# A change to a kernel

A Trainium2 kernel in raw Bass. Each change is traced through the code before it is run; then its result is given, and at the end why.

## The inputs

From the reference program:

~~~python
kernel_name = 'mk_xattn_ffn_d1_seqx_r8_4cc2b4'
~~~

The reference program's inputs, by name, type and shape:

~~~text
x: float32 [64, 128, 128]
ctx_1024: float32 [64, 77, 128]
L0_xattn_W_ih: float32 [512, 256]
L0_xattn_W_hh: float32 [512, 128]
L0_xattn_b_ih: float32 [512]
L0_xattn_b_hh: float32 [512]
L0_xattn_Wq: float32 [128, 128]
L0_xattn_Wout: float32 [128, 256]
L0_xattn_b_out: float32 [128]
L0_ffn_gate_w: float32 [8, 128]
L0_ffn_gate_b: float32 [8]
L0_ffn_expert_w: float32 [8, 128, 128]
L0_ffn_expert_b: float32 [8, 128]
~~~

## The kernel

This version passes the check below.

~~~python
from contextlib import ExitStack
import numpy as np
import concourse.bass as bass
from concourse import mybir
ALU = mybir.AluOpType
ACT = mybir.ActivationFunctionType
AX_X = mybir.AxisListType.X
F32 = mybir.dt.float32
BF16 = mybir.dt.bfloat16
B, T, D, S, E = 64, 128, 128, 77, 8
H = D
EPS = 1e-5
G = 2
NB = B // G
NC = NB // 2
J = 4
R = NB // J
NP = R // 2
PAIRS = B // 2
SA = 64
SB = S - SA
PC = 2 * S
TC = 2 * SB
PAD = (R - 2) * NC
U = 2
STEPS2 = T // U
TURNS = T * G
BIG = -1e30
FG = 4
FTILES = B // FG
FV = FG - 1
C_ID = 0
C_SEL = C_ID + 128
C_SEL2 = C_SEL + NB
C_FOLD = C_SEL2 + NB
C_MASK = C_FOLD + B
C_OWN = C_MASK + 2
C_PAR = C_OWN + 2 * NB
C_BIG = C_PAR + R
C_ONE = C_BIG + PC
C_ALL = C_ONE + NB
SLOT = (1, 2, 3, 0)
WEIGHT_FACTORS = (0.5, 0.5, 1.0, 0.5, 0.5, 0.5, 1.0, 0.5, 0.25, 0.25, 0.5, 0.25)
def constants():
    c = np.zeros((128, C_ALL), np.float32)
    c[:, C_ID:C_ID + 128] = np.eye(128)
    for pair in range(NC):
        for half in range(2):
            row = 32 * (pair // NP) + 2 * (pair % NP) + half
            c[row, C_SEL + half * NC + pair] = 1
            c[row, C_SEL2 + 2 * pair + half] = 1
    for r in range(128):
        c[r, C_FOLD + r % B] = 1.0 / T
    c[32:, C_MASK + 0] = -1
    c[64:, C_MASK + 1] = -1
    c[:, C_OWN:C_OWN + NB] = 1
    for i in range(NP):
        for j in range(J):
            first = C_OWN + NB + R * j + 2 * i
            c[32 * i:32 * i + TC, first:first + 2] = 1
    for parity in range(2):
        c[parity, C_PAR + parity:C_PAR + R:2] = 1
    for col in range(PC):
        half = col // SA if col < 2 * SA else (col - 2 * SA) // SB
        c[1 - half, C_BIG + col] = BIG
    c[[0, 32, 64], C_ONE:C_ONE + NB] = 1
    return c
def xattn_moe(nc, x_tbd, ctx_dup, w_gates, b_ih, b_hh, w_q, w_out, b_out,
              gate_w, gate_b, expert_w, expert_b, consts, out):
    x_tb = x_tbd.rearrange("t b d -> (t b) d")
    with ExitStack() as ctx:
        def sb(name, shape, dt):
            return ctx.enter_context(nc.sbuf_tensor(name, shape, dt))
        def sem(name):
            return ctx.enter_context(nc.semaphore(name))
        cst = sb("cst", [128, C_ALL], F32)
        ident = cst[:, C_ID:C_ID + 128]
        sel = cst[:, C_SEL:C_SEL + NB]
        sel2 = cst[:, C_SEL2:C_SEL2 + NB]
        fold = cst[:, C_FOLD:C_FOLD + B]
        own = cst[:, C_OWN:C_OWN + 2 * NB]
        def mask(n):
            return cst[:, C_MASK + n:C_MASK + n + 1]
        ctx_attn = sb("ctx_attn", [128, B * 128], F32)
        ctxT = ctx_attn[:, :].rearrange("p (b s) -> p b s", b=B)
        attn_all = ctx_attn[:, :].rearrange("p (t b) -> p t b", t=T)
        keys = sb("keys", [128, PAIRS, PC], F32)
        vals = sb("vals", [128, PAIRS, 128], F32)
        tails = sb("tails", [128, G * J, 128], F32)
        ctx_tails = sb("ctx_tails", [128, PAIRS, 2, SB], F32)
        zT = sb("zT", [128, B, T], F32)
        wf = sb("wf", [128, 13, 128], F32)
        wg = sb("wg", [128, 3, J, 4, 32], F32)
        wh = sb("wh", [128, 128], F32)
        wq = sb("wq", [128, H], F32)
        wo = sb("wo", [128, 128], F32)
        bi = sb("bi", [128, 4, 128], F32)
        bh = sb("bh", [128, 4, 128], F32)
        bhi = sb("bhi", [128, 4, 128], BF16)
        b3 = sb("b3", [128, J, 4, 32], BF16)
        ones = sb("ones", [128, NB], BF16)
        par = sb("par", [128, R], BF16)
        big = sb("big", [128, PC], BF16)
        onesf = sb("onesf", [B, 128], F32)
        bo = sb("bo", [128, 1], F32)
        ew = sb("ew", [128, E, 128], F32)
        eb = sb("eb", [128, E], F32)
        gw = sb("gw", [128, E], F32)
        gb = sb("gb", [B, E], F32)
        tg = [sb(f"tg{g}", [128, 5, 32], F32) for g in range(G)]
        c2 = [tg[g][:, 4, :] for g in range(G)]
        terms = [sb(f"terms{g}", [128, 2, 32], F32) for g in range(G)]
        tc = [sb(f"tc{g}", [128, 32], F32) for g in range(G)]
        h2 = [sb(f"h2_{g}", [128, 32], F32) for g in range(G)]
        hT = [sb(f"hT{g}", [128, PAD + NB], F32) for g in range(G)]
        neg_max = [sb(f"neg_max{g}", [128, 1], F32) for g in range(G)]
        expo = [sb(f"expo{g}", [128, PC], F32) for g in range(G)]
        den = [sb(f"den{g}", [128, 1], F32) for g in range(G)]
        rden = [sb(f"rden{g}", [128, 1], F32) for g in range(G)]
        aw = [sb(f"aw{g}", [128, PAD + 2 * NB], F32) for g in range(G)]
        vs = [sb(f"vs{g}", [128, 128], F32) for g in range(G)]
        xa = sb("xa", [128, D], F32)
        xb = sb("xb", [128, D], F32)
        st1 = sb("st1", [128, 6], F32)
        st2 = sb("st2", [128, 6], F32)
        mv1 = sb("mv1", [128, 2], F32)
        mv2 = sb("mv2", [128, 2], F32)
        ve1 = sb("ve1", [128, 1], F32)
        ve2 = sb("ve2", [128, 1], F32)
        rs1 = sb("rs1", [128, 1], F32)
        rs2 = sb("rs2", [128, 1], F32)
        mhalf = sb("mhalf", [128, 1], F32)
        xn = sb("xn", [128, D], F32)
        xT = [sb(f"xT{n}", [128, U * B], F32) for n in range(2)]
        y = sb("y", [128, D], F32)
        z = sb("z", [128, D], F32)
        zsum = sb("zsum", [128, D], F32)
        pooled = sb("pooled", [128, B], F32)
        lg = sb("lg", [B, E], F32)
        top = sb("top", [B, 8], F32)
        ntop = sb("ntop", [B, 1], F32)
        keep = sb("keep", [B, E], F32)
        ge = sb("ge", [B, E], F32)
        gk = sb("gk", [B, E], F32)
        gs = sb("gs", [B, 1], F32)
        gr = sb("gr", [B, 1], F32)
        gd = sb("gd", [B, B, E], F32)
        gates = sb("gates", [128, B, E], F32)
        gl = sb("gl", [128, 4, T], F32)
        tile_gates = sb("tile_gates", [128, 2, FG, E], F32)
        gated = sb("gated", [128, 2, T], F32)
        acc = sb("acc", [128, 2, FG, T], F32)
        xo = sb("xo", [128, 2, FG, D], F32)
        res = sb("res", [128, 2, FG, D], F32)
        bank = [ctx.enter_context(nc.psum_tensor(f"bank{n}", [128, 512], F32)) for n in range(8)]
        ps_gates = [bank[g][:, 0:128] for g in range(G)]
        ps_atT = [bank[g][:, 128:128 + NB] for g in range(G)]
        ps_row = [bank[2 + g][:, 0:PC] for g in range(G)]
        ps_a = [bank[2 + g][:, 256:256 + 2 * NB] for g in range(G)]
        ps_val = [bank[4 + g][:, 0:128] for g in range(G)]
        ps_xT = bank[6][:, 0:128]
        ps_y = bank[7][:, 0:128]
        ps_zT = bank[7][:, 128:256]
        s_kw = sem("kv_weights_loaded")
        s_bw = sem("biases_loaded")
        s_w = sem("weights_loaded")
        s_ctx = [sem(f"context_loaded{n}") for n in range(4)]
        s_ew = sem("expert_weights_loaded")
        s_ms = sem("memsets_done")
        s_pm = sem("pool_memsets_done")
        s_ws = sem("weights_scaled")
        s_b = sem("bias_chain")
        s_ct2 = sem("context_tails_packed")
        s_kp = sem("key_products")
        s_kc = sem("keys_copied")
        s_vp = sem("value_products")
        s_vc = sem("values_copied")
        s_gates = sem("gates_ready")
        s_tg = sem("gates_tanh")
        s_ct = sem("c_terms")
        s_c = sem("c_ready")
        s_tc = sem("c_tanh")
        s_h = sem("h_ready")
        s_hT = sem("h_transposed")
        s_sc = sem("scores_ready")
        s_mx = sem("neg_max_ready")
        s_ex = sem("exp_ready")
        s_rd = sem("rden_ready")
        s_eT = sem("exp_transposed")
        s_a = sem("weights_placed")
        s_vl = sem("values_ready")
        s_vs = sem("values_scaled")
        s_aT = sem("attn_transposed")
        s_at = sem("attn_ready")
        s_xa = sem("xa_loaded")
        s_x1 = sem("ln1_stats")
        s_x2 = sem("ln1_mean_var")
        s_xv = sem("ln1_var_eps")
        s_xs = sem("ln1_rstd")
        s_xn = sem("ln1_ready")
        s_xT = sem("ln1_transposed")
        s_xc = sem("ln1_copied")
        s_xb = sem("xb_loaded")
        s_yT = sem("attn_pair_transposed")
        s_y = sem("y_ready")
        s_y1 = sem("ln2_stats")
        s_y2 = sem("ln2_mean_var")
        s_yv = sem("ln2_var_eps")
        s_ys = sem("ln2_rstd")
        s_z = sem("z_ready")
        s_zs = sem("z_summed")
        s_zT = sem("z_transposed")
        s_zc = sem("z_stored")
        s_gt = sem("gating_tensor")
        s_gv = sem("gating_vector")
        s_gv2 = sem("gating_vector_chain")
        s_ga = sem("gating_scalar")
        s_fc = sem("tile_gates_ready")
        s_fp = sem("expert_products")
        s_fg = sem("expert_gelu_vector")
        s_fh = sem("expert_gelu_pool")
        s_fv = sem("expert_added_vector")
        s_fm = sem("expert_gated_pool")
        s_fx = sem("expert_added_pool")
        s_fT = sem("tile_transposed")
        s_fr = sem("tile_result")
        s_xo = [sem(f"residual_loaded{n}") for n in range(2)]
        s_out = [sem(f"tile_stored{n}") for n in range(2)]
        block = ctx.enter_context(nc.Block())
        def pair_of(columns, c, i):
            first = PAD + c - 2 * i * NC
            return columns[:, first:first + (2 * i + 1) * NC + 1:NC]
        def pairs_of(g, c, n, first, count):
            return ctxT[:, g * NB:(g + 1) * NB, first:first + count]\
                .rearrange("p (f c) s -> p c f s", f=2)[:, c:c + n, :, :]
        def turns():
            for k in range(TURNS):
                yield k, k // G, k % G
        @block.sync
        def _(sp):
            sp.dma_start(wo[:, :], w_out).then_inc(s_kw, 16)
            sp.dma_start(wq[:, :], w_q).then_inc(s_kw, 16)
            sp.dma_start(cst[:, :], consts).then_inc(s_kw, 16)
            for n in range(4):
                part = slice(n * B // 4, (n + 1) * B // 4)
                sp.dma_start(ctxT[:, part, :], ctx_dup[:, part, :]).then_inc(s_ctx[n], 16)
            sp.dma_start(xb[:, :], x_tb[0:128, :]).then_inc(s_xb, 16)
            sp.dma_start(ew[:, :, :], expert_w).then_inc(s_ew, 16)
            sp.dma_start(eb[:, :], expert_b).then_inc(s_ew, 16)
            sp.dma_start(gw[:, :], gate_w).then_inc(s_ew, 16)
            sp.dma_start(gb[:, :], gate_b).then_inc(s_ew, 16)
            for n in range(1, STEPS2 + 1):
                if n < STEPS2:
                    sp.wait_ge(s_xn, n)
                    sp.dma_start(xa[:, :], x_tb[n * 128:(n + 1) * 128, :]).then_inc(s_xa, 16)
                if n >= 2:
                    sp.wait_ge(s_y, n - 1)
                    sp.dma_start(xb[:, :], x_tb[(n - 1) * 128:n * 128, :]).then_inc(s_xb, 16)
            def load_x(tile):
                sp.dma_start(xo[:, tile % 2, :, :], x_tbd[:, tile * FG:(tile + 1) * FG, :])\
                    .then_inc(s_xo[tile % 2], 16)
            for tile in range(2):
                load_x(tile)
            for tile in range(FTILES):
                sp.wait_ge(s_fr, tile + 1)
                sp.dma_start(out[:, tile * FG:(tile + 1) * FG, :], res[:, tile % 2, :, :])\
                    .then_inc(s_out[tile % 2], 16)
                sp.wait_ge(s_out[tile % 2], 16 * (tile // 2 + 1))
                if tile + 2 < FTILES:
                    load_x(tile + 2)
        @block.gpsimd
        def _(pool):
            pool.memset(mhalf[:, :], -0.5).then_inc(s_pm, 1)
            pool.memset(zsum[:, :], 0.0).then_inc(s_zs, 1)
            pool.wait_ge(s_pm, 1)
            def pack_tails(g):
                for n in range(2):
                    pool.wait_ge(s_ctx[2 * g + n], 16)
                pool.tensor_copy(ctx_tails[:, g * NC:(g + 1) * NC, :, :], pairs_of(g, 0, NC, SA, SB)).then_inc(s_ct2, 1)
            def rstd1(n):
                pool.wait_ge(s_x2, n + 1)
                pool.tensor_scalar(ve1[:, :], mv1[:, 1:2], EPS, None, ALU.add).then_inc(s_xv, 1)
                pool.wait_ge(s_xv, n + 1)
                pool.tensor_tensor(rs1[:, :], ve1[:, :], mhalf[:, :], ALU.pow).then_inc(s_xs, 1)
            def rstd2(n):
                pool.wait_ge(s_y2, n + 1)
                pool.tensor_scalar(ve2[:, :], mv2[:, 1:2], EPS, None, ALU.add).then_inc(s_yv, 1)
                pool.wait_ge(s_yv, n + 1)
                pool.tensor_tensor(rs2[:, :], ve2[:, :], mhalf[:, :], ALU.pow).then_inc(s_ys, 1)
                pool.wait_ge(s_z, n + 1)
                pool.wait_ge(s_zs, n + 1)
                pool.tensor_tensor(zsum[:, :], zsum[:, :], z[:, :], ALU.add).then_inc(s_zs, 1)
            rstd1(0)
            for g in range(G):
                pack_tails(g)
            rstd1(1)
            for n in range(STEPS2):
                if n + 2 < STEPS2:
                    rstd1(n + 2)
                rstd2(n)
            pool.wait_ge(s_gv, 5)
            for n in range(FTILES):
                for e in range(E):
                    k = n * E + e
                    if e == 0:
                        pool.wait_ge(s_fc, n + 1)
                    pool.wait_ge(s_fh, k + 1)
                    if k >= 2:
                        pool.wait_ge(s_fx, k - 1)
                    pool.tensor_tensor(gated[:, e % 2, :], gl[:, k % 4, :],
                                       tile_gates[:, n % 2, FV, e:e + 1].to_broadcast([128, T]), ALU.mult)\
                        .then_inc(s_fm, 1)
                    if e == 0 and n >= 2:
                        pool.wait_ge(s_fT, n - 1)
                    pool.wait_ge(s_fm, k + 1)
                    if k >= 1:
                        pool.wait_ge(s_fx, k)
                    before = attn_all[:, :, n * FG + FV] if e == 0 else acc[:, n % 2, FV, :]
                    pool.tensor_tensor(acc[:, n % 2, FV, :], gated[:, e % 2, :], before, ALU.add)\
                        .then_inc(s_fx, 1)
        @block.scalar
        def _(act):
            act.dma_start(xa[:, :], x_tb[0:128, :]).then_inc(s_xa, 16)
            act.dma_start(bi[:, :, :], b_ih).then_inc(s_bw, 16)
            act.dma_start(bh[:, :, :], b_hh).then_inc(s_bw, 16)
            act.dma_start(bo[:, :], b_out).then_inc(s_bw, 16)
            act.dma_start(wf[:, :, :], w_gates).then_inc(s_w, 16)
            def copy_xT(n):
                act.wait_ge(s_xT, n + 1)
                act.copy(xT[n % 2][:, :], ps_xT).then_inc(s_xc, 1)
            def store_z(n):
                act.wait_ge(s_zT, n + 1)
                act.copy(zT[:, :, n * U:(n + 1) * U].rearrange("p b u -> p u b"),
                         ps_zT.rearrange("p (u b) -> p u b", u=U)).then_inc(s_zc, 1)
            copy_xT(0)
            for n in range(10):
                act.wait_ge(s_kp, n + 1)
                if n < 8:
                    to, part = keys[:, 4 * n:4 * n + 4, 0:2 * SA], bank[n % 2][:, :]
                    part = part.rearrange("p (q c) -> p q c", q=4)
                else:
                    to = keys[:, 16 * (n - 8):16 * (n - 7), 2 * SA:]
                    part = bank[n % 2][:, 0:NC * TC].rearrange("p (q c) -> p q c", q=16)
                act.activation(to, part, ACT.Copy, scale=0.5).then_inc(s_kc, 1)
            def exps(k, g):
                act.wait_ge(s_mx, k + 1)
                act.activation(expo[g][:, :], ps_row[g], ACT.Exp, bias=neg_max[g][:, 0:1],
                               accum_out=den[g][:, :]).then_inc(s_ex, 1)
            def gates_tanh(k, g):
                act.wait_ge(s_gates, k + 1)
                act.activation(tg[g][:, 0:4, :].rearrange("p m h -> p (m h)"), ps_gates[g], ACT.Tanh)\
                    .then_inc(s_tg, 1)
            def c_tanh(k, g):
                act.wait_ge(s_c, k + 1)
                act.activation(tc[g][:, :], c2[g], ACT.Tanh, scale=0.5).then_inc(s_tc, 1)
            def attn(k, t, g):
                act.wait_ge(s_aT, k + 1)
                act.activation(attn_all[:, t, g * NB:(g + 1) * NB], ps_atT[g], ACT.Tanh, bias=bo[:, 0:1])\
                    .then_inc(s_at, 1)
            act.wait_ge(s_bw, 48)
            for k, t, g in turns():
                if k >= 1:
                    exps(k - 1, (k - 1) % G)
                gates_tanh(k, g)
                c_tanh(k, g)
                if k >= 1:
                    attn(k - 1, (k - 1) // G, (k - 1) % G)
                if k % 4 == 1 and k // 4 + 1 < STEPS2:
                    copy_xT(k // 4 + 1)
                if k % 4 == 0 and k >= 8:
                    store_z(k // 4 - 2)
            exps(TURNS - 1, G - 1)
            attn(TURNS - 1, T - 1, G - 1)
            store_z(STEPS2 - 2)
            store_z(STEPS2 - 1)
            act.wait_ge(s_gv, 3)
            act.activation(ge[:, :], lg[:, :], ACT.Exp, bias=ntop[:, 0:1]).then_inc(s_ga, 1)
            for n in range(FTILES):
                for e in range(E):
                    k = n * E + e
                    act.wait_ge(s_fp, k + 1)
                    for_vector, for_pool = bank[k % 4][:, 0:FV * T], bank[k % 4][:, FV * T:]
                    if k >= 4:
                        act.wait_ge(s_fm, k - 3)
                    act.activation(gl[:, k % 4, :], for_pool, ACT.Gelu, bias=eb[:, e:e + 1]).then_inc(s_fh, 1)
                    act.activation(for_vector, for_vector, ACT.Gelu, bias=eb[:, e:e + 1]).then_inc(s_fg, 1)
        @block.vector
        def _(dve):
            dve.memset(onesf[:, :], 1.0)
            for g in range(G):
                dve.memset(c2[g], 0.0)
                dve.memset(hT[g][:, :], 0.0)
                dve.memset(aw[g][:, :], 0.0)
                dve.memset(bank[2 + g][:, :], 0.0).then_inc(s_ms, 1)
            dve.wait_ge(s_kw, 48)
            dve.tensor_copy(par[:, :], cst[:, C_PAR:C_PAR + R])
            dve.tensor_copy(big[:, :], cst[:, C_BIG:C_BIG + PC])
            dve.tensor_copy(ones[:, :], cst[:, C_ONE:C_ONE + NB]).then_inc(s_ms, 1)
            def ln1_stats(n):
                dve.wait_ge(s_xa, 16 * (n + 1))
                dve.bn_stats(st1[:, :], xa[:, :]).then_inc(s_x1, 1)
            def ln1_mean_var(n):
                dve.wait_ge(s_x1, n + 1)
                dve.bn_aggr(mv1[:, :], st1[:, :]).then_inc(s_x2, 1)
            def ln1_apply(n):
                dve.wait_ge(s_xs, n + 1)
                if n >= 1:
                    dve.wait_ge(s_xT, n)
                dve.tensor_scalar(xn[:, :], xa[:, :], mv1[:, 0:1], rs1[:, 0:1], ALU.subtract, ALU.mult)\
                    .then_inc(s_xn, 1)
            ln1_stats(0)
            ln1_mean_var(0)
            ln1_apply(0)
            dve.wait_ge(s_w, 16)
            for blk in range(12):
                dve.tensor_scalar(wg[:, blk // 4, :, SLOT[blk % 4], :], wf[:, blk, :].rearrange("p (q h) -> p q h", q=J),
                                  WEIGHT_FACTORS[blk], None, ALU.mult)
            dve.tensor_scalar(wh[:, :], wf[:, 12, :], 0.5, None, ALU.mult).then_inc(s_ws, 1)
            dve.wait_ge(s_bw, 48)
            dve.tensor_tensor(bi[:, :, :], bi[:, :, :], bh[:, :, :], ALU.add).then_inc(s_b, 1)
            dve.wait_ge(s_b, 1)
            for m in (0, 1, 3):
                dve.tensor_scalar(bi[:, m, :], bi[:, m, :], 0.5, None, ALU.mult).then_inc(s_b, 1)
            dve.wait_ge(s_b, 4)
            dve.tensor_copy(bhi[:, :, :], bi[:, :, :]).then_inc(s_b, 1)
            dve.wait_ge(s_b, 5)
            dve.scalar_tensor_tensor(out=bh[:, :, :], in0=bhi[:, :, :], scalar=mask(0), in1=bi[:, :, :],
                                     op0=ALU.mult, op1=ALU.add).then_inc(s_b, 1)
            dve.wait_ge(s_b, 6)
            dve.tensor_copy(bhi[:, :, :], bh[:, :, :]).then_inc(s_b, 1)
            dve.wait_ge(s_b, 7)
            for m in range(4):
                dve.scalar_tensor_tensor(
                    out=b3[:, :, SLOT[m], :], in0=bhi[:, m, :].rearrange("p (q h) -> p q h", q=J), scalar=mask(1),
                    in1=bh[:, m, :].rearrange("p (q h) -> p q h", q=J), op0=ALU.mult, op1=ALU.add)\
                    .then_inc(s_ws, 1)
            ln1_stats(1)
            ln1_mean_var(1)
            for n in range(10):
                dve.wait_ge(s_vp, n + 1)
                if n < 8:
                    dve.tensor_copy(vals[:, 4 * n:4 * n + 4, :].rearrange("p q c -> p (q c)"), bank[4 + n % 2][:, :])\
                        .then_inc(s_vc, 1)
                else:
                    dve.tensor_copy(tails[:, J * (n - 8):J * (n - 7), :].rearrange("p q c -> p (q c)"),
                                    bank[2 + n % 2][:, :]).then_inc(s_vc, 1)
            def row_max(k, g):
                dve.wait_ge(s_sc, k + 1)
                dve.tensor_reduce(neg_max[g][:, :], ps_row[g], AX_X, ALU.max, negate=True).then_inc(s_mx, 1)
            def c_terms(k, g):
                dve.wait_ge(s_tg, k + 1)
                dve.scalar_tensor_tensor(out=terms[g][:, :, :], in0=tg[g][:, 1:3, :], scalar=1.0, in1=tg[g][:, 3:5, :],
                                         op0=ALU.add, op1=ALU.mult).then_inc(s_ct, 1)
                dve.wait_ge(s_ct, k + 1)
                dve.scalar_tensor_tensor(out=c2[g], in0=terms[g][:, 1, :], scalar=0.5,
                                         in1=terms[g][:, 0, :], op0=ALU.mult, op1=ALU.add).then_inc(s_c, 1)
            def place_weights(k, g):
                dve.wait_ge(s_eT, k + 1)
                dve.tensor_tensor(aw[g][:, PAD:], ps_a[g], own, ALU.mult).then_inc(s_a, 1)
            def h_out(k, g):
                dve.wait_ge(s_tc, k + 1)
                dve.scalar_tensor_tensor(out=h2[g][:, :], in0=tg[g][:, 0, :], scalar=1.0, in1=tc[g][:, :],
                                         op0=ALU.add, op1=ALU.mult).then_inc(s_h, 1)
                dve.wait_ge(s_h, k + 1)
                dve.transpose(hT[g][:, PAD:], h2[g][:, :]).then_inc(s_hT, 1)
            def one_over_sum(k, g):
                dve.wait_ge(s_ex, k + 1)
                dve.reciprocal(rden[g][:, :], den[g][:, :]).then_inc(s_rd, 1)
            def scale_values(k, g):
                dve.wait_ge(s_vl, k + 1)
                dve.wait_ge(s_rd, k + 1)
                dve.tensor_scalar(vs[g][:, :], ps_val[g], rden[g][:, 0:1], None, ALU.mult).then_inc(s_vs, 1)
            def ln2_add(n):
                dve.wait_ge(s_yT, n + 1)
                dve.wait_ge(s_xb, 16 * (n + 1))
                dve.tensor_tensor(y[:, :], ps_y, xb[:, :], ALU.add).then_inc(s_y, 1)
            def ln2_stats(n):
                dve.wait_ge(s_y, n + 1)
                dve.bn_stats(st2[:, :], y[:, :]).then_inc(s_y1, 1)
            def ln2_mean_var(n):
                dve.wait_ge(s_y1, n + 1)
                dve.bn_aggr(mv2[:, :], st2[:, :]).then_inc(s_y2, 1)
            def ln2_apply(n):
                dve.wait_ge(s_ys, n + 1)
                if n >= 1:
                    dve.wait_ge(s_zT, n)
                    dve.wait_ge(s_zs, n + 1)
                dve.tensor_scalar(z[:, :], y[:, :], mv2[:, 0:1], rs2[:, 0:1], ALU.subtract, ALU.mult)\
                    .then_inc(s_z, 1)
            for k, t, g in turns():
                if k >= 1:
                    row_max(k - 1, (k - 1) % G)
                c_terms(k, g)
                if k >= 1:
                    place_weights(k - 1, (k - 1) % G)
                h_out(k, g)
                if k >= 1:
                    one_over_sum(k - 1, (k - 1) % G)
                    scale_values(k - 1, (k - 1) % G)
                n = k // 4
                if k % 4 == 0:
                    if n + 1 < STEPS2:
                        ln1_apply(n + 1)
                if k % 4 == 1 and n >= 1:
                    ln2_add(n - 1)
                if k % 4 == 2 and n >= 1:
                    ln2_stats(n - 1)
                    ln2_mean_var(n - 1)
                if k % 4 == 3:
                    if n >= 1:
                        ln2_apply(n - 1)
                    if n + 2 < STEPS2:
                        ln1_stats(n + 2)
                        ln1_mean_var(n + 2)
            row_max(TURNS - 1, G - 1)
            place_weights(TURNS - 1, G - 1)
            one_over_sum(TURNS - 1, G - 1)
            scale_values(TURNS - 1, G - 1)
            ln2_add(STEPS2 - 1)
            ln2_stats(STEPS2 - 1)
            ln2_mean_var(STEPS2 - 1)
            ln2_apply(STEPS2 - 1)
            dve.wait_ge(s_gt, 1)
            dve.tensor_copy(pooled[:, :], bank[4][:, 0:B]).then_inc(s_gv, 1)
            dve.wait_ge(s_gt, 2)
            dve.wait_ge(s_ew, 64)
            dve.tensor_tensor(lg[:, :], bank[4][0:B, B:B + E], gb[:, :], ALU.add).then_inc(s_gv, 1)
            dve.wait_ge(s_gv, 2)
            dve.max(top[:, :], lg[:, :]).then_inc(s_gv2, 1)
            dve.wait_ge(s_gv2, 1)
            dve.tensor_scalar(ntop[:, :], top[:, 0:1], -1.0, None, ALU.mult).then_inc(s_gv, 1)
            dve.tensor_scalar(keep[:, :], lg[:, :], top[:, 1:2], None, ALU.is_ge).then_inc(s_gv2, 1)
            dve.wait_ge(s_ga, 1)
            dve.wait_ge(s_gv2, 2)
            dve.tensor_tensor(gk[:, :], ge[:, :], keep[:, :], ALU.mult).then_inc(s_gv2, 1)
            dve.wait_ge(s_gv2, 3)
            dve.tensor_reduce(gs[:, :], gk[:, :], AX_X, ALU.add).then_inc(s_gv2, 1)
            dve.wait_ge(s_gv2, 4)
            dve.reciprocal(gr[:, :], gs[:, :]).then_inc(s_gv2, 1)
            dve.wait_ge(s_gv2, 5)
            dve.tensor_scalar(ge[:, :], gk[:, :], gr[:, 0:1], None, ALU.mult).then_inc(s_gv2, 1)
            dve.wait_ge(s_gv2, 6)
            dve.tensor_tensor(gd[:, :, :], ge[:, :].unsqueeze(1).to_broadcast([B, B, E]),
                              cst[0:B, C_ID:C_ID + B].unsqueeze(2).to_broadcast([B, B, E]), ALU.mult)\
                .then_inc(s_gv, 1)
            dve.wait_ge(s_gt, 3)
            dve.tensor_copy(gates[:, :, :], bank[5][:, :].rearrange("p (b e) -> p b e", e=E)).then_inc(s_gv, 1)
            dve.wait_ge(s_gv, 5)
            def copy_gates(n):
                dve.tensor_copy(tile_gates[:, n % 2, :, :], gates[:, n * FG:(n + 1) * FG, :]).then_inc(s_fc, 1)
            def add_expert(n, e):
                k = n * E + e
                dve.wait_ge(s_fg, k + 1)
                if e == 0:
                    if n >= 2:
                        dve.wait_ge(s_fT, n - 1)
                    dve.wait_ge(s_fc, n + 1)
                for q in range(FV):
                    if q != 1 and k >= 1:
                        dve.wait_ge(s_fv, (k - 1) * FV + (2 if q == 0 else q + 1))
                    before = attn_all[:, :, n * FG + q].unsqueeze(1) if e == 0 else acc[:, n % 2, q:q + 1, :]
                    dve.scalar_tensor_tensor(
                        out=acc[:, n % 2, q:q + 1, :], in0=bank[k % 4][:, q * T:(q + 1) * T].unsqueeze(1),
                        scalar=tile_gates[:, n % 2, q, e:e + 1], in1=before, op0=ALU.mult, op1=ALU.add)\
                        .then_inc(s_fv, 1)
            def result(n):
                dve.wait_ge(s_fT, n + 1)
                dve.wait_ge(s_xo[n % 2], 16 * (n // 2 + 1))
                if n >= 2:
                    dve.wait_ge(s_out[n % 2], 16 * (n // 2))
                dve.tensor_tensor(res[:, n % 2, :, :], bank[6 + n % 2][:, :].rearrange("p (b d) -> p b d", b=FG),
                                  xo[:, n % 2, :, :], ALU.add).then_inc(s_fr, 1)
            copy_gates(0)
            for n in range(FTILES):
                for e in range(E):
                    add_expert(n, e)
                    if e == 6 and n >= 1:
                        result(n - 1)
                    if e == 6 and n + 1 < FTILES:
                        copy_gates(n + 1)
            result(FTILES - 1)
        @block.tensor
        def _(pe):
            mm = pe.matmul
            pe.wait_ge(s_kw, 48)
            pe.wait_ge(s_xn, 1)
            pe.transpose(ps_xT, xn[:, :], ident).then_inc(s_xT, 1)
            for n in range(10):
                g, c = divmod(4 * n, NC) if n < 8 else (n - 8, 0)
                if n < 8:
                    if n % 4 == 0:
                        for part in range(2):
                            pe.wait_ge(s_ctx[2 * g + part], 16)
                    of_keys, width = pairs_of(g, c, 4, 0, SA), 8 * SA
                else:
                    pe.wait_ge(s_ct2, g + 1)
                    of_keys, width = ctx_tails[:, g * NC:(g + 1) * NC, :, :].rearrange("p c f s -> p (c f s)"), NC * TC
                if n >= 2:
                    pe.wait_ge(s_kc, n - 1)
                mm(bank[n % 2][:, 0:width], wq[:, :], of_keys, start=True, stop=True).then_inc(s_kp, 1)
                if n >= 2:
                    pe.wait_ge(s_vc, n - 1)
                for q in range(4):
                    if n < 8:
                        for half in range(2):
                            last = mm(bank[4 + n % 2][64 * half:64 * half + 64, 128 * q:128 * q + 128],
                                      ctxT[:, g * NB + half * NC + c + q, 0:SA], wo[:, :], start=True, stop=True)
                    else:
                        for i in range(NP):
                            last = mm(bank[2 + n % 2][32 * i:32 * i + TC, 128 * q:128 * q + 128],
                                      ctx_tails[:, g * NC + NP * q + i, :, :].rearrange("p f s -> p (f s)"), wo[:, :],
                                      start=True, stop=True)
                last.then_inc(s_vp, 1)
            def quadrant(n):
                return slice(32 * n, 32 * n + 32)
            def rows_of(j, rows):
                return slice(32 * j, 32 * j + rows)
            def x_gates(t, g):
                pe.wait_ge(s_xc, t // U + 1)
                of_x = xT[t // U % 2][:, (t % U) * B + g * NB:(t % U) * B + (g + 1) * NB]
                for q in range(J):
                    mm(ps_gates[g][quadrant(q), :], ones[:, :], b3[:, q, :, :], start=True, stop=False,
                       skip_group_check=True)
                for q in range(J):
                    last = mm(ps_gates[g][quadrant(q), :], of_x, wg[:, 0, q, :, :], start=False, stop=False,
                              skip_group_check=True)
                return last
            def attn_gates(k, t, g):
                pe.wait_ge(s_at, k - 1)
                of_attn = attn_all[:, t - 1, g * NB:(g + 1) * NB]
                for q in range(J):
                    last = mm(ps_gates[g][quadrant(q), :], of_attn, wg[:, 1, q, :, :], start=False, stop=True,
                              skip_group_check=True)
                last.then_inc(s_gates, 1)
            def h_uses(g, is_last):
                of_h = hT[g][:, PAD:]
                if not is_last:
                    for q in range(J):
                        mm(ps_gates[g][quadrant(q), :], of_h, wg[:, 2, q, :, :], start=False, stop=False,
                           skip_group_check=True)
                for q in range(J):
                    mm(ps_atT[g][quadrant(q), :], wh[:, quadrant(q)], of_h, start=is_last, stop=False,
                       skip_group_check=True)
            def open_scores(g):
                for j in range(J):
                    mm(ps_row[g][rows_of(j, R), :], par[:, :], big[:, :], start=True, stop=False, skip_group_check=True)
            def scores(k, g, pairs):
                for i in pairs:
                    for j in range(J):
                        width = 2 * i + 2
                        last = mm(ps_row[g][rows_of(j, width), :], pair_of(hT[g], j * NP + i, i),
                                  keys[:, g * J * NP + j * NP + i, :], start=False, stop=(i == 0),
                                  skip_group_check=True)
                return last
            def transpose_exp(k, g):
                pe.wait_ge(s_ex, k + 1)
                for q in range(J):
                    mm(ps_a[g][quadrant(q), 0:NB], expo[g][:, quadrant(q)], sel, start=True, stop=True,
                       skip_group_check=True)
                for i in range(NP):
                    last = mm(ps_a[g][rows_of(i, TC), NB:], expo[g][:, 2 * SA:], sel2, start=True, stop=True,
                              skip_group_check=True)
                last.then_inc(s_eT, 1)
            def values(k, g):
                pe.wait_ge(s_a, k + 1)
                for j in range(J):
                    mm(ps_val[g][rows_of(j, R), :], aw[g][:, PAD + NB + R * j:PAD + NB + R * (j + 1)], tails[:, g * J + j, :],
                       start=True, stop=False, skip_group_check=True)
                for i in (3, 2, 1, 0):
                    for j in range(J):
                        width = 2 * i + 2
                        last = mm(ps_val[g][rows_of(j, width), :], pair_of(aw[g], j * NP + i, i),
                                  vals[:, g * J * NP + j * NP + i, :], start=False, stop=(i == 0),
                                  skip_group_check=True)
                last.then_inc(s_vl, 1)
            def transpose_attn(k, g):
                pe.wait_ge(s_vs, k + 1)
                for q in range(J):
                    last = mm(ps_atT[g][quadrant(q), :], vs[g][:, quadrant(q)], sel, start=False, stop=True,
                              skip_group_check=True)
                last.then_inc(s_aT, 1)
            def transpose_x(n):
                pe.wait_ge(s_xn, n + 1)
                pe.wait_ge(s_xc, n)
                pe.transpose(ps_xT, xn[:, :], ident).then_inc(s_xT, 1)
            def transpose_y(n):
                pe.wait_ge(s_at, 4 * n + 4)
                if n >= 1:
                    pe.wait_ge(s_zc, n)
                pe.transpose(ps_y, attn_all[:, n * U:(n + 1) * U, :].rearrange("p u b -> p (u b)"), ident)\
                    .then_inc(s_yT, 1)
            def transpose_z(n):
                pe.wait_ge(s_z, n + 1)
                pe.transpose(ps_zT, z[:, :], ident).then_inc(s_zT, 1)
            pe.wait_ge(s_ws, 5)
            pe.wait_ge(s_ms, G + 1)
            pe.wait_ge(s_kc, 10)
            for g in range(G):
                x_gates(0, g).then_inc(s_gates, 1)
            pe.wait_ge(s_vc, 10)
            for k, t, g in turns():
                if t >= 1:
                    attn_gates(k, t, g)
                if k >= 1:
                    h_uses((k - 1) % G, (k - 1) // G == T - 1)
                open_scores(g)
                if k % 4 == 1 and k // 4 + 1 < STEPS2:
                    transpose_x(k // 4 + 1)
                if k % 4 == 1 and k >= 5:
                    transpose_y(k // 4 - 1)
                if k % 4 == 0 and k >= 8:
                    transpose_z(k // 4 - 2)
                if k >= 1:
                    transpose_exp(k - 1, (k - 1) % G)
                if t + 1 < T:
                    pe.wait_ge(s_tg, k + 1)
                    x_gates(t + 1, g)
                if k >= 1:
                    values(k - 1, (k - 1) % G)
                pe.wait_ge(s_hT, k + 1)
                scores(k, g, (3, 2))
                if k >= 1:
                    transpose_attn(k - 1, (k - 1) % G)
                scores(k, g, (1, 0)).then_inc(s_sc, 1)
            k, g = TURNS - 1, G - 1
            h_uses(g, True)
            transpose_z(STEPS2 - 2)
            transpose_exp(k, g)
            values(k, g)
            transpose_attn(k, g)
            transpose_y(STEPS2 - 1)
            transpose_z(STEPS2 - 1)
            pe.wait_ge(s_zs, STEPS2 + 1)
            pe.wait_ge(s_ew, 64)
            mm(bank[4][:, 0:B], zsum[:, :], fold, start=True, stop=True).then_inc(s_gt, 1)
            pe.wait_ge(s_gv, 1)
            mm(bank[4][0:B, B:B + E], pooled[:, :], gw[:, :], start=True, stop=True).then_inc(s_gt, 1)
            pe.wait_ge(s_gv, 4)
            mm(bank[5][:, :], onesf[:, :], gd[:, :, :].rearrange("p b e -> p (b e)"), start=True, stop=True)\
                .then_inc(s_gt, 1)
            pe.wait_ge(s_zc, STEPS2)
            def tile_back(n):
                pe.wait_ge(s_fv, (n + 1) * E * FV)
                pe.wait_ge(s_fx, (n + 1) * E)
                if n >= 2:
                    pe.wait_ge(s_fr, n - 1)
                for q in range(FG):
                    last = pe.transpose(bank[6 + n % 2][:, q * 128:(q + 1) * 128], acc[:, n % 2, q, :], ident)
                last.then_inc(s_fT, 1)
            for n in range(FTILES):
                for e in range(E):
                    k = n * E + e
                    if k >= 4:
                        pe.wait_ge(s_fv, (k - 3) * FV)
                    pe.matmul(bank[k % 4][:, :], ew[:, e, :],
                              zT[:, n * FG:(n + 1) * FG, :].rearrange("p b t -> p (b t)"),
                              start=True, stop=True).then_inc(s_fp, 1)
                    if e == 6 and n >= 1:
                        tile_back(n - 1)
            tile_back(FTILES - 1)
def kernel(x, ctx_1024, L0_xattn_W_ih, L0_xattn_W_hh, L0_xattn_b_ih, L0_xattn_b_hh, L0_xattn_Wq,
           L0_xattn_Wout, L0_xattn_b_out, L0_ffn_gate_w, L0_ffn_gate_b, L0_ffn_expert_w, L0_ffn_expert_b):
    import concourse.bacc as bacc
    from concourse.bass_utils import run_bass_kernel_spmd as run
    x, context = np.asarray(x), np.asarray(ctx_1024)
    w_ih, w_hh, w_out = (np.asarray(a) for a in (L0_xattn_W_ih, L0_xattn_W_hh, L0_xattn_Wout))
    c_t = context.transpose(2, 0, 1)
    ctx_dup = np.zeros((D, B, 128), np.float32)
    ctx_dup[:, :, :S] = c_t
    for k in (1, 2):
        ctx_dup[:, :, SA + k * SB:SA + (k + 1) * SB] = c_t[:, :, SA:]
    w_gates = np.concatenate([w_ih[:, :D].T, w_ih[:, D:].T, w_hh.T, w_out[:, D:].T], axis=1)
    def bias_rows(b):
        rows = np.zeros((128, 4 * 128), np.float32)
        rows[[0, 32, 64]] = np.asarray(b)
        return rows.reshape(128, 4, 128)
    arrays = {
        "x_tbd": x.transpose(1, 0, 2),
        "ctx_dup": ctx_dup,
        "w_gates": w_gates.reshape(128, 13, 128),
        "b_ih": bias_rows(L0_xattn_b_ih),
        "b_hh": bias_rows(L0_xattn_b_hh),
        "w_q": np.asarray(L0_xattn_Wq),
        "w_out": w_out[:, :D].T,
        "b_out": np.asarray(L0_xattn_b_out).reshape(128, 1),
        "gate_w": np.asarray(L0_ffn_gate_w).T,
        "gate_b": np.repeat(np.asarray(L0_ffn_gate_b)[None, :], B, axis=0),
        "expert_w": np.asarray(L0_ffn_expert_w).transpose(2, 0, 1),
        "expert_b": np.asarray(L0_ffn_expert_b).T,
        "consts": constants(),
    }
    arrays = {k: np.ascontiguousarray(v) for k, v in arrays.items()}
    nc = bacc.Bacc("TRN2", target_bir_lowering=False, num_devices=1)
    ins = {k: nc.dram_tensor(f"in_{k}", v.shape, mybir.dt.from_np(v.dtype), kind="ExternalInput").ap()
           for k, v in arrays.items()}
    out = nc.dram_tensor("out", (T, B, D), F32, kind="ExternalOutput").ap()
    xattn_moe(nc, **ins, out=out)
    got = run(nc, [{f"in_{k}": v for k, v in arrays.items()}], core_ids=[0]).results[0]["out"]
    return np.ascontiguousarray(np.asarray(got).transpose(1, 0, 2))
~~~

## The check

Each version is built for the chip and then run in the instruction-level simulator with its race detector on. The run must end, and the outputs must be finite and agree with the reference within bounds. A version can fail by a data race, a semaphore race, a deadlock, NaN or inf, wrong values, a read of memory that it has not written, or a refusal by the build. The simulator fills memory that was never written with NaN and refuses most reads of bytes that still belong to an earlier tile.

## Change 1, to the kernel above

~~~diff
--- before.py
+++ after.py
@@ -233,9 +233,6 @@
         def pairs_of(g, c, n, first, count):
             return ctxT[:, g * NB:(g + 1) * NB, first:first + count]\
                 .rearrange("p (f c) s -> p c f s", f=2)[:, c:c + n, :, :]
-        def turns():
-            for k in range(TURNS):
-                yield k, k // G, k % G
         @block.sync
         def _(sp):
             sp.dma_start(wo[:, :], w_out).then_inc(s_kw, 16)
@@ -249,13 +246,17 @@
             sp.dma_start(eb[:, :], expert_b).then_inc(s_ew, 16)
             sp.dma_start(gw[:, :], gate_w).then_inc(s_ew, 16)
             sp.dma_start(gb[:, :], gate_b).then_inc(s_ew, 16)
-            for n in range(1, STEPS2 + 1):
-                if n < STEPS2:
-                    sp.wait_ge(s_xn, n)
-                    sp.dma_start(xa[:, :], x_tb[n * 128:(n + 1) * 128, :]).then_inc(s_xa, 16)
-                if n >= 2:
-                    sp.wait_ge(s_y, n - 1)
-                    sp.dma_start(xb[:, :], x_tb[(n - 1) * 128:n * 128, :]).then_inc(s_xb, 16)
+            def load_xa(n):
+                sp.wait_ge(s_xn, n)
+                sp.dma_start(xa[:, :], x_tb[n * 128:(n + 1) * 128, :]).then_inc(s_xa, 16)
+            load_xa(1)
+            load_xa(2)
+            for n in range(STEPS2):
+                if n >= 1:
+                    sp.wait_ge(s_y, n)
+                    sp.dma_start(xb[:, :], x_tb[n * 128:(n + 1) * 128, :]).then_inc(s_xb, 16)
+                if n + 3 < STEPS2:
+                    load_xa(n + 3)
             def load_x(tile):
                 sp.dma_start(xo[:, tile % 2, :, :], x_tbd[:, tile * FG:(tile + 1) * FG, :])\
                     .then_inc(s_xo[tile % 2], 16)
@@ -294,9 +295,10 @@
             for g in range(G):
                 pack_tails(g)
             rstd1(1)
+            rstd1(2)
             for n in range(STEPS2):
-                if n + 2 < STEPS2:
-                    rstd1(n + 2)
+                if n + 3 < STEPS2:
+                    rstd1(n + 3)
                 rstd2(n)
             pool.wait_ge(s_gv, 5)
             for n in range(FTILES):
@@ -358,19 +360,21 @@
                 act.activation(attn_all[:, t, g * NB:(g + 1) * NB], ps_atT[g], ACT.Tanh, bias=bo[:, 0:1])\
                     .then_inc(s_at, 1)
             act.wait_ge(s_bw, 48)
-            for k, t, g in turns():
-                if k >= 1:
-                    exps(k - 1, (k - 1) % G)
-                gates_tanh(k, g)
-                c_tanh(k, g)
-                if k >= 1:
-                    attn(k - 1, (k - 1) // G, (k - 1) % G)
-                if k % 4 == 1 and k // 4 + 1 < STEPS2:
-                    copy_xT(k // 4 + 1)
-                if k % 4 == 0 and k >= 8:
-                    store_z(k // 4 - 2)
-            exps(TURNS - 1, G - 1)
-            attn(TURNS - 1, T - 1, G - 1)
+            for t in range(T):
+                gates_tanh(2 * t, 0)
+                if t >= 1:
+                    attn(2 * t - 1, t - 1, 1)
+                c_tanh(2 * t, 0)
+                gates_tanh(2 * t + 1, 1)
+                c_tanh(2 * t + 1, 1)
+                if t % 2 == 0 and t // 2 + 1 < STEPS2:
+                    copy_xT(t // 2 + 1)
+                if t % 2 == 1 and t >= 5:
+                    store_z(t // 2 - 2)
+                exps(2 * t, 0)
+                exps(2 * t + 1, 1)
+                attn(2 * t, t, 0)
+            attn(TURNS - 1, T - 1, 1)
             store_z(STEPS2 - 2)
             store_z(STEPS2 - 1)
             act.wait_ge(s_gv, 3)
@@ -436,6 +440,7 @@
                     .then_inc(s_ws, 1)
             ln1_stats(1)
             ln1_mean_var(1)
+            ln1_apply(1)
             for n in range(10):
                 dve.wait_ge(s_vp, n + 1)
                 if n < 8:
@@ -487,35 +492,32 @@
                     dve.wait_ge(s_zs, n + 1)
                 dve.tensor_scalar(z[:, :], y[:, :], mv2[:, 0:1], rs2[:, 0:1], ALU.subtract, ALU.mult)\
                     .then_inc(s_z, 1)
-            for k, t, g in turns():
-                if k >= 1:
-                    row_max(k - 1, (k - 1) % G)
-                c_terms(k, g)
-                if k >= 1:
-                    place_weights(k - 1, (k - 1) % G)
-                h_out(k, g)
-                if k >= 1:
-                    one_over_sum(k - 1, (k - 1) % G)
-                    scale_values(k - 1, (k - 1) % G)
-                n = k // 4
-                if k % 4 == 0:
-                    if n + 1 < STEPS2:
-                        ln1_apply(n + 1)
-                if k % 4 == 1 and n >= 1:
-                    ln2_add(n - 1)
-                if k % 4 == 2 and n >= 1:
-                    ln2_stats(n - 1)
-                    ln2_mean_var(n - 1)
-                if k % 4 == 3:
+            for t in range(T):
+                n = t // 2
+                for g in range(G):
+                    c_terms(2 * t + g, g)
+                    h_out(2 * t + g, g)
+                row_max(2 * t, 0)
+                if t % 2 == 0:
+                    if n >= 1:
+                        ln2_add(n - 1)
+                    if n + 2 < STEPS2:
+                        ln1_stats(n + 2)
+                        ln1_mean_var(n + 2)
+                else:
                     if n >= 1:
                         ln2_apply(n - 1)
                     if n + 2 < STEPS2:
-                        ln1_stats(n + 2)
-                        ln1_mean_var(n + 2)
-            row_max(TURNS - 1, G - 1)
-            place_weights(TURNS - 1, G - 1)
-            one_over_sum(TURNS - 1, G - 1)
-            scale_values(TURNS - 1, G - 1)
+                        ln1_apply(n + 2)
+                row_max(2 * t + 1, 1)
+                for g in range(G):
+                    place_weights(2 * t + g, g)
+                    one_over_sum(2 * t + g, g)
+                scale_values(2 * t, 0)
+                if t % 2 == 0 and n >= 1:
+                    ln2_stats(n - 1)
+                    ln2_mean_var(n - 1)
+                scale_values(2 * t + 1, 1)
             ln2_add(STEPS2 - 1)
             ln2_stats(STEPS2 - 1)
             ln2_mean_var(STEPS2 - 1)
@@ -644,14 +646,15 @@
             def open_scores(g):
                 for j in range(J):
                     mm(ps_row[g][rows_of(j, R), :], par[:, :], big[:, :], start=True, stop=False, skip_group_check=True)
-            def scores(k, g, pairs):
-                for i in pairs:
+            def scores(k, g):
+                pe.wait_ge(s_hT, k + 1)
+                for i in (3, 2, 1, 0):
                     for j in range(J):
                         width = 2 * i + 2
                         last = mm(ps_row[g][rows_of(j, width), :], pair_of(hT[g], j * NP + i, i),
                                   keys[:, g * J * NP + j * NP + i, :], start=False, stop=(i == 0),
                                   skip_group_check=True)
-                return last
+                last.then_inc(s_sc, 1)
             def transpose_exp(k, g):
                 pe.wait_ge(s_ex, k + 1)
                 for q in range(J):
@@ -661,18 +664,19 @@
                     last = mm(ps_a[g][rows_of(i, TC), NB:], expo[g][:, 2 * SA:], sel2, start=True, stop=True,
                               skip_group_check=True)
                 last.then_inc(s_eT, 1)
-            def values(k, g):
+            def tail_values(k, g):
                 pe.wait_ge(s_a, k + 1)
                 for j in range(J):
-                    mm(ps_val[g][rows_of(j, R), :], aw[g][:, PAD + NB + R * j:PAD + NB + R * (j + 1)], tails[:, g * J + j, :],
-                       start=True, stop=False, skip_group_check=True)
-                for i in (3, 2, 1, 0):
+                    mm(ps_val[g][rows_of(j, R), :], aw[g][:, PAD + NB + R * j:PAD + NB + R * (j + 1)],
+                       tails[:, g * J + j, :], start=True, stop=False, skip_group_check=True)
+            def values(g, pairs):
+                for i in pairs:
                     for j in range(J):
                         width = 2 * i + 2
                         last = mm(ps_val[g][rows_of(j, width), :], pair_of(aw[g], j * NP + i, i),
                                   vals[:, g * J * NP + j * NP + i, :], start=False, stop=(i == 0),
                                   skip_group_check=True)
-                last.then_inc(s_vl, 1)
+                return last
             def transpose_attn(k, g):
                 pe.wait_ge(s_vs, k + 1)
                 for q in range(J):
@@ -683,14 +687,17 @@
                 pe.wait_ge(s_xn, n + 1)
                 pe.wait_ge(s_xc, n)
                 pe.transpose(ps_xT, xn[:, :], ident).then_inc(s_xT, 1)
-            def transpose_y(n):
+            def transpose_y(n, stored):
                 pe.wait_ge(s_at, 4 * n + 4)
+                if stored >= 1:
+                    pe.wait_ge(s_zc, stored)
+                pe.transpose(ps_y, attn_all[:, n * U:(n + 1) * U, :].rearrange("p u b -> p (u b)"), ident)\
+                    .then_inc(s_yT, 1)
+            def transpose_z(n, adds):
+                pe.wait_ge(s_y, adds)
+                pe.wait_ge(s_z, n + 1)
                 if n >= 1:
                     pe.wait_ge(s_zc, n)
-                pe.transpose(ps_y, attn_all[:, n * U:(n + 1) * U, :].rearrange("p u b -> p (u b)"), ident)\
-                    .then_inc(s_yT, 1)
-            def transpose_z(n):
-                pe.wait_ge(s_z, n + 1)
                 pe.transpose(ps_zT, z[:, :], ident).then_inc(s_zT, 1)
             pe.wait_ge(s_ws, 5)
             pe.wait_ge(s_ms, G + 1)
@@ -698,38 +705,45 @@
             for g in range(G):
                 x_gates(0, g).then_inc(s_gates, 1)
             pe.wait_ge(s_vc, 10)
-            for k, t, g in turns():
+            for t in range(T):
+                ka, kb = 2 * t, 2 * t + 1
                 if t >= 1:
-                    attn_gates(k, t, g)
-                if k >= 1:
-                    h_uses((k - 1) % G, (k - 1) // G == T - 1)
-                open_scores(g)
-                if k % 4 == 1 and k // 4 + 1 < STEPS2:
-                    transpose_x(k // 4 + 1)
-                if k % 4 == 1 and k >= 5:
-                    transpose_y(k // 4 - 1)
-                if k % 4 == 0 and k >= 8:
-                    transpose_z(k // 4 - 2)
-                if k >= 1:
-                    transpose_exp(k - 1, (k - 1) % G)
+                    attn_gates(ka, t, 0)
+                    h_uses(1, False)
+                    transpose_attn(kb - 2, 1)
                 if t + 1 < T:
-                    pe.wait_ge(s_tg, k + 1)
-                    x_gates(t + 1, g)
-                if k >= 1:
-                    values(k - 1, (k - 1) % G)
-                pe.wait_ge(s_hT, k + 1)
-                scores(k, g, (3, 2))
-                if k >= 1:
-                    transpose_attn(k - 1, (k - 1) % G)
-                scores(k, g, (1, 0)).then_inc(s_sc, 1)
-            k, g = TURNS - 1, G - 1
-            h_uses(g, True)
-            transpose_z(STEPS2 - 2)
-            transpose_exp(k, g)
-            values(k, g)
-            transpose_attn(k, g)
-            transpose_y(STEPS2 - 1)
-            transpose_z(STEPS2 - 1)
+                    pe.wait_ge(s_tg, ka + 1)
+                    x_gates(t + 1, 0)
+                if t >= 1:
+                    attn_gates(kb, t, 1)
+                for g in range(G):
+                    open_scores(g)
+                if t % 2 == 0 and t // 2 + 1 < STEPS2:
+                    transpose_x(t // 2 + 1)
+                if t % 2 == 0 and t >= 2:
+                    transpose_y(t // 2 - 1, t // 2 - 2)
+                if t % 2 == 1 and t >= 5:
+                    transpose_z(t // 2 - 2, t // 2)
+                if t + 1 < T:
+                    pe.wait_ge(s_tg, kb + 1)
+                    x_gates(t + 1, 1)
+                scores(ka, 0)
+                scores(kb, 1)
+                transpose_exp(ka, 0)
+                h_uses(0, t == T - 1)
+                tail_values(ka, 0)
+                values(0, (3, 2))
+                transpose_exp(kb, 1)
+                values(0, (1, 0)).then_inc(s_vl, 1)
+                tail_values(kb, 1)
+                values(1, (3, 2))
+                transpose_attn(ka, 0)
+                values(1, (1, 0)).then_inc(s_vl, 1)
+            h_uses(1, True)
+            transpose_z(STEPS2 - 2, STEPS2 - 1)
+            transpose_attn(TURNS - 1, 1)
+            transpose_y(STEPS2 - 1, STEPS2 - 1)
+            transpose_z(STEPS2 - 1, STEPS2)
             pe.wait_ge(s_zs, STEPS2 + 1)
             pe.wait_ge(s_ew, 64)
             mm(bank[4][:, 0:B], zsum[:, :], fold, start=True, stop=True).then_inc(s_gt, 1)
~~~

### Trace

1. Hunks in order.
   - `turns()` is removed.
   - sync: `load_xa(1)` and `load_xa(2)` come up front, then per n an `xb` load and `load_xa(n+3)` (xa, xb, s_xn, s_y, s_xa, s_xb).
   - Pool: `rstd1(2)` is added, and the loop runs `rstd1(n+3)`.
   - ACT: one trip per t, in the order gates_tanh(A), attn(B of t-1), c_tanh(A), gates_tanh(B), c_tanh(B), copy_xT or store_z, exps A, exps B, attn(A).
   - DVE: `ln1_apply(1)` is added before the value copies, and the loop is reordered per t.
   - PE: `scores` is made whole, `values` is split into `tail_values` and `values(g, pairs)`, `transpose_y`/`transpose_z` get new waits (bank 7, s_y, s_zc), and the loop and tail are reordered.

2. Names. `turns()` had three users (ACT, DVE, PE) and all are replaced. The later expert loops bind their own `k`, `n`, `e`. `values` returns `last`, and both `values(.., (1, 0))` calls add s_vl, A then B. Operands are the same slices as before.

3. Does the main loop cycle at t=0 (ka=0, kb=1)?
   - PE skips attn_gates and waits s_tg>=1. ACT `gates_tanh(0)` needs s_gates>=1, given by the prelude's `x_gates(0, g).then_inc`.
   - PE transpose_x(1) needs s_xn>=2, from the prelude `ln1_apply(1)`, and s_xc>=1. PE then waits s_tg>=2. ACT reaches gates_tanh(1) after c_tanh(0), which needs DVE `c_terms(0)`, first in DVE's trip.
   - scores(0) and scores(1) need s_hT 1 and 2, which DVE gives before any row_max. transpose_exp(0) needs s_ex>=1. tail_values(0) needs s_a>=1.
   - DVE row_max(1) precedes place_weights(0), so exps(1) is free. DVE place_weights(1) needs s_eT>=2; PE gets there after tail_values(0), whose s_a is already given.
   - scale_values(0) needs s_vl>=1, and transpose_attn(0) needs s_vs>=1. ACT attn(0) ends the trip. No cycle.

4. Middle trip t=5 (ka=10, kb=11).
   - attn_gates(10) waits s_at>=9, which is attn(8), at the end of ACT's t=4. `transpose_attn(9, 1)` waits s_vs>=10, the last item of DVE's t=4 trip.
   - ACT does gates_tanh(10), then attn(9) with s_aT>=10. attn_gates(11) waits s_at>=10, which is exactly that. This closes.

5. Bits and conflicts in banks 0 and 1. For g=0 the order is attn_gates, s_tg, x_gates(t+1) with start=True, h_uses(0), transpose_attn(ka), s_at, attn_gates. The clear therefore precedes the first `ps_atT` write, which overwrites, and nothing clears before the accumulating transpose_attn. For g=1 it is x_gates(t+1,1), then at t+1 h_uses(1), transpose_attn, attn_gates: the same order.
   - Does ACT read bank 1 during h_uses(1)? gates_tanh(kb-2) was awaited by `pe.wait_ge(s_tg, kb + 1)` one trip back.
   - On the last trip that wait is absent for both groups. scores waits s_hT, which follows s_tc, s_c and s_tg, so the gates reads are over before h_uses(.., True).

6. Banks 2 and 3. transpose_exp(ka) writes bank 2 after s_ex>=ka+1, and exps followed s_mx, so row_max and exps are both done. place_weights reads bank 2 while PE waits s_a. `open_scores` for both groups runs a trip later, after s_a reached kb-1. For t=0, s_ms and `pe.wait_ge(s_vc, 10)` cover memsets and tail copies.

7. Banks 4 and 5. tail_values(ka) opens bank 4 with start=True; transpose_exp(kb) in between hits bank 3 only. The scale_values(ka-2) read was awaited through s_vs by transpose_attn(ka-2). Bank 5's read was awaited by `transpose_attn(kb - 2, 1)` at the trip's start. The transpose_attn(ka) between the halves of values(1) writes bank 0, with its group in bank 5 untouched.

8. SBUF reuse.
   - hT[1] is overwritten by h_out(kb), behind the gates of kb, issued after h_uses(1); hT[0] likewise.
   - aw[g] is rewritten after s_eT(k), later on PE than values(k-2). Matmuls complete in program order by the Trainium skill's tensor engine page.
   - vs[1] is rewritten after s_vl(kb), later than transpose_attn(kb-2). expo[g] is rewritten after s_sc(k), later than transpose_exp(k-2). den and neg_max: one_over_sum's s_ex wait lies between uses.
   - DVE reads after its own writes go through s_ct, s_h, s_rd, s_y, s_y1, s_x1.

9. LN1 chain. DVE even t=2n does stats and mean_var(n+2); odd t=2n+1 does apply(n+2). Transposing m+1 at t=2m needs apply(m+1), done at t=2m-1.
   - sync: load_xa(2) after s_xn>=2; load_xa(3) after s_xn>=3 (t=1), used at t=2. load_xa(4) sits behind s_y>=1 (t=2) and s_xn>=4 (t=3), used at t=4. Each xa load follows the apply that read xa, and that apply needs the previous full s_xa, so no two loads share a wait.
   - Prelude: apply(1) needs s_xs>=2. Pool first packs tails, waiting only on context DMAs. It also needs s_xT>=1, PE's first transpose. Neither depends on DVE's value copies.
   - mv1 at t=0 is overwritten after apply(1) waited s_xs>=2, so Pool's read is over.
   - xT: copy_xT(n) at t=2n-2 replaces tile n-2, last read by x_gates(2n-3) in trip 2n-4, ordered by s_xT.

10. Pool interleave: rstd1(3) needs s_x2>=4, at t=2; rstd2(0) needs s_y2>=1, at the end of t=2. At t=3 apply(0) for LN2 needs s_ys>=1, then ln1_apply(3) needs s_xs>=4; both are available. zsum then adds before rstd1(4), whose statistic comes at t=4. Last: rstd1(63) is at n=60, and DVE's last stats are for 63.

11. Bank 7 is shared by ps_y and ps_zT. Could the store collide with a transpose or an add?
   - t=4: transpose_y(1, 0). t=5: transpose_z(0, 2) waits s_y>=2, so ln2_add(1) is done; s_z>=1 came at t=3. store_z(0) follows in ACT's t=5.
   - t=6: transpose_y(2, 1) waits s_zc>=1. t=7: transpose_z(1, 3) waits s_y>=3 and s_zc>=1.
   - t=62: y(30, 29), with store_z(28) giving 29 at t=61. t=63: z(29, 31), with ln2_add(30) at t=62.
   - Tail: z(62, 63) also needs s_zc>=62, given at t=127. transpose_attn(255) precedes y(63, 63). ACT does attn(255), then store_z(62), giving s_zc 63. Then z(63, 64) waits s_y>=64. All are ordered and reachable.
   - DVE apply(n-1) at odd t waits s_zT>=n-1, supplied by transpose_z(n-2) in the same trip before scores; that needs only s_y>=n and s_z>=n-1 from earlier trips. At t=5 this is s_zT>=1, supplied.

12. xb: load n waits s_y>=n; ln2_add(n) waits 16(n+1), one load per step, the last being n=63 behind s_y>=63. The z buffer is rewritten after s_zT and s_zs. Expert-phase banks 0 and 1 are free, since transpose_y(63) waited s_at>=256.

13. Every removed wait has an equivalent. The riskiest access is the shared bank 7, closed by `pe.wait_ge(s_y, adds)` together with `pe.wait_ge(s_zc, stored)`. The counts reach their targets on the first, middle and last trips, so a pass is expected.

Verdict before the run: it passes the check (chance of passing: 91 in 100).

### Result

The version passed the check. It also gave the right result on a Trainium2 chip.

## Why change 1 passed

A near version failed with a data race:

~~~text
PsumBankConflict: PSUM bank conflict (core 0): PE WRITE(bank7) and the earlier Activation READ(bank7) both use PSUM bank 7, partitions 0-31, and nothing orders them: the earlier instruction is Activation instruction #1166 and engine PE is only synchronized with Activation instructions through #1165.
Prior Instruction I-4220 : ACT TensorCopy wait:S[z_transposed]>=63 out=[dt.float32@zT_set+124:[[8192, 128], [1, 2], [128, 64]]] in=[dt.float32@bank7_set+128:[[512, 128], [1, 128]]]  update:S[z_stored]++1
[cut]
~~~

From that version to this one:

~~~diff
--- before.py
+++ after.py
@@ -688,8 +688,8 @@
                 pe.wait_ge(s_xc, n)
                 pe.transpose(ps_xT, xn[:, :], ident).then_inc(s_xT, 1)
-            def transpose_y(n):
+            def transpose_y(n, stored):
                 pe.wait_ge(s_at, 4 * n + 4)
-                if n >= 2:
-                    pe.wait_ge(s_zc, n - 1)
+                if stored >= 1:
+                    pe.wait_ge(s_zc, stored)
                 pe.transpose(ps_y, attn_all[:, n * U:(n + 1) * U, :].rearrange("p u b -> p (u b)"), ident)\
                     .then_inc(s_yT, 1)
@@ -722,5 +722,5 @@
                     transpose_x(t // 2 + 1)
                 if t % 2 == 0 and t >= 2:
-                    transpose_y(t // 2 - 1)
+                    transpose_y(t // 2 - 1, t // 2 - 2)
                 if t % 2 == 1 and t >= 5:
                     transpose_z(t // 2 - 2, t // 2)
@@ -743,5 +743,5 @@
             transpose_z(STEPS2 - 2, STEPS2 - 1)
             transpose_attn(TURNS - 1, 1)
-            transpose_y(STEPS2 - 1)
+            transpose_y(STEPS2 - 1, STEPS2 - 1)
             transpose_z(STEPS2 - 1, STEPS2)
             pe.wait_ge(s_zs, STEPS2 + 1)
~~~

The easiest place to break is bank 7 after the last trip. `ps_y` and `ps_zT` are different columns of one bank, and PE runs `transpose_z(STEPS2 - 2, ...)` just before `transpose_y(STEPS2 - 1, ...)`. ACT's tail is `attn(TURNS - 1, T - 1, 1)`, then `store_z(STEPS2 - 2)`, which reads bank 7. `s_at >= 256` therefore covers the attn but not the store behind it. Here `stored` is 63, and `s_zc` reaches 63 only when `store_z(62)` completes, so PE's write waits for that read.

The near version waited `s_zc >= n - 1`, which is 62 for n = 63: one store short. Its message shows an ACT read of bank 7 at column 128 that updates `z_stored`, with PE synchronized only through #1165, one before it. The message prints `z_transposed >= 63`, offset 124 and a stride of 128, which fit T = 128 and `store_z(62)`. That is again `store_z(STEPS2 - 2)`. The PE instruction is not named; it is likely the tail `transpose_y`.

The message and the Trainium skill's PSUM page give the rule: two engines may not touch one bank and quadrant at once, even in disjoint columns. In the other direction, `pe.wait_ge(s_y, adds)` keeps `transpose_z` off DVE's read of `ps_y`.

The trace in hindsight. The forecast was right, by the right cause. Step 11 decided it: it followed the tail to `store_z(62)`, "giving s_zc 63", ahead of `transpose_y(63, 63)`.

One clause there is false: "that needs only s_y>=n and s_z>=n-1 from earlier trips". `transpose_z(n-2)` also waits `s_zc >= n-2` once n is 3 or more: 1 at t=7, 29 at t=63. `store_z(n-3)` in ACT's trip t-2 supplies it, so no cycle follows.

The simulator pass settles the doubts about cycles and ordering for this version. The chip run shows a right result there.

To carry over. When a software pipeline is reordered around a shared PSUM bank, recount each wait in the tail separately: a count that fits the loop can be one short in the tail, where one more `transpose_z` and its store come before the `transpose_y` that waits.
